# A change to a kernel

A Trainium2 kernel in raw Bass. Each change is traced through the code before it is run; then its result is given, and at the end why.

## The inputs

From the reference program:

~~~python
kernel_name = 'mk_hybrid_d2_jaxref_r8_e9b8e3'
~~~

The reference program's inputs, by name, type and shape:

~~~text
L0_attn_a_x: float32 [4, 1024, 128]
L0_attn_a_ln_gamma: float32 [128]
L0_attn_a_ln_beta: float32 [128]
L0_attn_a_W_up: float32 [128, 128]
L0_attn_a_b_up: float32 [128]
L0_attn_a_conv_w: float32 [64, 1, 3]
L0_attn_a_conv_b: float32 [64]
L0_attn_a_W_delta: float32 [64, 64]
L0_attn_a_b_delta: float32 [64]
L0_attn_a_W_B: float32 [64, 32]
L0_attn_a_W_C: float32 [64, 32]
L0_attn_a_A_log: float32 [64, 32]
L0_attn_a_D: float32 [64]
L0_attn_a_W_down: float32 [64, 128]
L0_attn_a_b_down: float32 [128]
L0_attn_b_W: float32 [128, 128]
L0_ffn_w_router: float32 [128]
L0_ffn_W_qkv: float32 [384, 128]
L0_ffn_W_out: float32 [128, 128]
L0_ffn_g1: float32 [128]
L0_ffn_g2: float32 [128]
L0_ffn_W1: float32 [341, 128]
L0_ffn_W2: float32 [341, 128]
L0_ffn_W3: float32 [128, 341]
L1_attn_a_WQ: float32 [128, 128]
L1_attn_a_WK: float32 [128, 128]
L1_attn_a_WV: float32 [128, 128]
L1_attn_a_WO: float32 [128, 128]
L1_attn_b_ln_g: float32 [128]
L1_attn_b_ln_b: float32 [128]
L1_attn_b_W_in: float32 [512, 128]
L1_attn_b_W_x: float32 [96, 256]
L1_attn_b_W_dt: float32 [256, 64]
L1_attn_b_b_dt: float32 [256]
L1_attn_b_W_out: float32 [128, 256]
L1_attn_b_conv_w: float32 [256, 1, 4]
L1_attn_b_conv_b: float32 [256]
L1_attn_b_A_log: float32 [256, 16]
L1_attn_b_D_param: float32 [256]
L1_attn_b_alpha: float32 [1]
L1_ffn_wqkv: float32 [2, 128, 1536]
L1_ffn_q_scale: float32 [2, 64]
L1_ffn_k_scale: float32 [2, 64]
L1_ffn_wo: float32 [2, 512, 128]
L1_ffn_ln_g: float32 [2, 128]
L1_ffn_ln_b: float32 [2, 128]
L1_ffn_w1: float32 [2, 128, 682]
L1_ffn_b1: float32 [2, 682]
L1_ffn_w2: float32 [2, 341, 128]
L1_ffn_b2: float32 [2, 128]
~~~

## The kernel

This version passes the check below. Parts that the changes do not touch are left out, as marked.

~~~python
from contextlib import ExitStack
import numpy as np
import concourse.bass as bass
from concourse import mybir
F32 = mybir.dt.float32
BF16 = mybir.dt.bfloat16
U32 = mybir.dt.uint32
ALU = mybir.AluOpType
ACT = mybir.ActivationFunctionType
AX_X = mybir.AxisListType.X
P = 128
D = 128
BATCH, SEQ = 4, 1024
TOK = BATCH * SEQ
TILES = TOK // P
# ... lines 16 to 21 left out
        self.sem, self.base = sem, 0
    def at(self, n):
        return self.base + n
# ... lines 25 to 28 left out
def layernorm(k, second_eps=None, pool_first=None, sp_first=None):
    nc = k.nc
    EPS = 1e-5
    X = k.X
    stats, moments, factor = (k.count(n) for n in ("ln_stats", "ln_moments", "ln_factor"))
    STEPS = 4 if second_eps is None else 9
    with ExitStack() as mem:
        def sb(name, shape):
            return mem.enter_context(nc.sbuf_tensor(k.name("ln_" + name), [P, TILES] + shape, F32))
        ST, MV = sb("stats", [6]), sb("moments", [2])
        VAR, RSTD, VAR2, RSTD2, LESS, SHIFT = (sb(n, []) for n in ("var", "rstd", "var2", "rstd2", "less", "shift"))
        block = mem.enter_context(nc.Block())
        def row(r, q):
            return r[:, TPB * q:TPB * (q + 1)]
        def tiles(q):
            return range(TPB * q, TPB * (q + 1))
        def of_act(t):
            return second_eps is None and t % 2 == 1
        @block.vector
        def _(dve):
            def aggregate(q):
                dve.wait_ge(stats.sem, stats.at(q + 1))
                for t in tiles(q):
                    mv = dve.bn_aggr(MV[:, t, :], ST[:, t, :])
                mv.then_inc(moments.sem, 1)
            for q in range(BATCH):
                for t in tiles(q):
                    st = dve.bn_stats(ST[:, t, :], X[:, t, :])
                st.then_inc(stats.sem, 1)
                if q:
                    aggregate(q - 1)
            aggregate(BATCH - 1)
            for q in range(BATCH):
                dve.wait_ge(factor.sem, factor.at(STEPS * q + 2))
                for t in tiles(q):
                    if not of_act(t):
                        dve.tensor_scalar(k.Zpad[:, k.zindex(t), :], X[:, t, :], MV[:, t, 0:1], RSTD[:, t:t + 1], ALU.subtract, ALU.mult)
        @block.sync
        def _(sp):
            if sp_first:
                sp_first(sp)
        @block.scalar
        def _(act):
            for q in range(BATCH):
                act.wait_ge(factor.sem, factor.at(STEPS * (q + 1)))
                for t in tiles(q):
                    if second_eps is not None:
                        act.activation(k.ZZ[:, t, :], X[:, t, :], ACT.Identity, scale=RSTD2[:, t:t + 1], bias=SHIFT[:, t:t + 1])
                    elif of_act(t):
                        act.activation(k.Zpad[:, k.zindex(t), :], X[:, t, :], ACT.Identity, scale=RSTD[:, t:t + 1], bias=SHIFT[:, t:t + 1])
        @block.gpsimd
        def _(pool):
            half = k.minus_half[:, 0:TPB]
            if pool_first:
                pool_first(pool)
            for q in range(BATCH):
                s = STEPS * q
                var = MV[:, TPB * q:TPB * (q + 1), 1]
                pool.wait_ge(moments.sem, moments.at(q + 1))
                pool.tensor_scalar(row(VAR, q), var, 1.0, EPS, ALU.mult, ALU.add).then_inc(factor.sem, 1)
                pool.wait_ge(factor.sem, factor.at(s + 1))
                pool.tensor_tensor(row(RSTD, q), row(VAR, q), half, ALU.pow).then_inc(factor.sem, 1)
                if second_eps is not None:
                    pool.wait_ge(factor.sem, factor.at(s + 2))
                    pool.tensor_tensor(row(VAR, q), var, row(RSTD, q), ALU.mult).then_inc(factor.sem, 1)
                    pool.wait_ge(factor.sem, factor.at(s + 3))
                    pool.tensor_tensor(row(VAR2, q), row(VAR, q), row(RSTD, q), ALU.mult).then_inc(factor.sem, 1)
                    pool.wait_ge(factor.sem, factor.at(s + 4))
                    pool.tensor_scalar(row(VAR, q), row(VAR2, q), 1.0, second_eps, ALU.mult, ALU.add).then_inc(factor.sem, 1)
                    pool.wait_ge(factor.sem, factor.at(s + 5))
                    pool.tensor_tensor(row(VAR2, q), row(VAR, q), half, ALU.pow).then_inc(factor.sem, 1)
                    pool.wait_ge(factor.sem, factor.at(s + 6))
                    pool.tensor_tensor(row(RSTD2, q), row(VAR2, q), row(RSTD, q), ALU.mult).then_inc(factor.sem, 1)
                pool.tensor_scalar(row(LESS, q), MV[:, TPB * q:TPB * (q + 1), 0], -1.0, 0.0, ALU.mult, ALU.add).then_inc(factor.sem, 1)
                pool.wait_ge(factor.sem, factor.at(s + STEPS - 1))
                pool.tensor_tensor(row(SHIFT, q), row(LESS, q), row(RSTD if second_eps is None else RSTD2, q), ALU.mult).then_inc(factor.sem, 1)
    for s in (stats, moments):
        s.passed(BATCH)
    factor.passed(STEPS * BATCH)
def scan(k, batches, halves_n, delta, du, parts, rows, stored, sel, a_col, fold, diag, u, out, gate, spare):
    nc = k.nc
    J, U = 16, 4
    M = fold.shape[1]
# ... lines 112 to 118 stand in the diff
    with ExitStack() as mem:
        b_lane = k.arena[4].rearrange("p (s t) -> p s t", t=SEQ)
# ... lines 121 to 126 stand in the diff
        def two(first):
            return k.psum[:, first * BANK:(first + 2) * BANK]
        def decay(s):
            return two(4 * (s % 2))
        def ahead(o, j, n):
            if isinstance(j, int) and j + n >= J:
                return (o + 1, j + n - J) if o + 1 < len(runs) else None
            return o, j + n
        def steps(eng, body, begin=None):
            for o in range(len(runs)):
                if begin:
                    begin(o)
                with eng.Fori(0, J // U - 2) as jj:
                    for s in range(U):
                        body(o, jj * U + s, s)
                for j in range(J - 2 * U, J):
                    body(o, j, j % U)
        @block.sync
        def _(sp):
            for s in credited:
                sp.sem_inc(s.sem, U)
            sp.wait_ge(*stored)
            def body(o, j, s):
                sp.wait_ge(input_up.sem, input_up.at(o * J + j - U + 1))
                for place, source in rows(runs[o][0], j):
                    sp.dma_start(b_lane[place, s % U, :], source).then_inc(lane_in[s % U].sem, 16)
            steps(sp, body)
        @block.tensor
# ... lines 155 to 160 stand in the diff
            def begin(o):
                b, hf = runs[o]
                pe.wait_ge(y_taken.sem, y_taken.at(o))
                for c in range(2):
                    pe.matmul(bank[6 + c][0:M, :], diag(hf), u(b, hf, c), start=True, stop=False, skip_group_check=True)
            def body(o, j, s):
# ... lines 167 to 172 stand in the diff
                mm.then_inc(summed.sem, 1)
            spread_c(0, 0)
            steps(pe, body, begin)
        @block.scalar
        def _(act):
            def decay_of(o, j, s):
# ... lines 179 to 197 stand in the diff
            def scan_step(o, j, s):
                i = o * J + j
                dve.wait_ge(decay_up.sem, decay_up.at(i + 1))
                dve.wait_ge(input_up.sem, input_up.at(i + 1))
                dve.tensor_tensor_scan(state[s % U], decay(s), inputs[:, s % 2], 0.0, ALU.mult, ALU.add).then_inc(
                    scanned.sem, 1)
            def take(o):
                b, hf = runs[o]
                dve.wait_ge(summed.sem, summed.at((o + 1) * J))
                dve.tensor_tensor(out(b, hf), two(6)[0:M, :], gate(b, hf), ALU.mult).then_inc(y_taken.sem, 1)
            def body(o, j, s):
                i = o * J + j
                if ahead(o, j, 1):
                    scan_step(*ahead(o, j, 1), s + 1)
# ... lines 212 to 223 stand in the diff
        s.passed(n * J // U * 16 * pieces)
def mamba_small(k):
    nc, w = k.nc, k.w
    DI, NS, KC = 64, 32, 3
    layernorm(k, second_eps=1e-5, sp_first=k.load_first)
    first_weights(k)
    A = k.arena
    FT = A[1]
    LEFT = k.arena_wide[:, 0:BATCH * (SEQ + KC - 1)].rearrange("p (b t) -> p b t", b=BATCH)
    R = A[3][0:DI].rearrange("p (b t) -> p b t", b=BATCH)
    DELTA = A[1].rearrange("p (b t) -> p b t", b=BATCH)
    U = A[0].rearrange("p (b t) -> p b t", b=BATCH)
    DU = A[2].rearrange("p (b t) -> p b t", b=BATCH)
    TMP = A[4].rearrange("p (s t) -> p s t", t=SEQ)
    PARTS = A[5].bitcast(BF16)[:, 0:BATCH * SEQ].rearrange("p (b t) -> p b t", b=BATCH)
    NPART = 3 * NS
    bank, psum = k.bank, k.psum
    def two(first):
        return psum[:, first * BANK:(first + 2) * BANK]
    names = ("turned", "normed", "left_up", "right_up", "left", "right", "conv", "u", "residual")
    turned, normed, left_up, right_up, left, right, conv, u_up, resid = cs = [k.count("m1_" + n) for n in names]
    mem = ExitStack()
    selt = mem.enter_context(nc.sbuf_tensor("m1_sel", [NPART, 16 * P], BF16))
    loaded, later = k.count("m1_sel_in"), k.count("later")
    with nc.Block() as block:
        @block.sync
        def _(sp):
            sp.dma_start(selt[:, :], k.dram["c_sel1"]).then_inc(loaded.sem, 16)
            k.load_later(sp, later)
            sp.wait_ge(loaded.sem, loaded.at(16))
        @block.tensor
        def _(pe):
            for b in range(BATCH):
                if b:
                    pe.wait_ge(normed.sem, normed.at(b))
                for j in range(TPB):
                    mm = pe.transpose(bank[j // 4][:, P * (j % 4):P * (j % 4 + 1)], k.ZZ[:, b * TPB + j, :], k.ident)
                mm.then_inc(turned.sem, 1)
                pe.wait_ge(normed.sem, normed.at(b + 1))
                if b:
                    pe.wait_ge(left.sem, left.at(b + 1))
                for c in range(2):
                    mm = pe.matmul(bank[2 + c], w["up_left2"], FT[:, b * SEQ + c * BANK:][:, 0:BANK], start=True, stop=True)
                mm.then_inc(left_up.sem, 1)
                if b:
                    pe.wait_ge(right.sem, right.at(b))
                for c in range(2):
                    mm = pe.matmul(bank[4 + c][0:DI, :], w["W_up"][:, DI:2 * DI], FT[:, b * SEQ + c * BANK:][:, 0:BANK],
                                   start=True, stop=True)
                mm.then_inc(right_up.sem, 1)
        @block.vector
        def _(dve):
            dve.memset(LEFT[:, :, 0:KC - 1], 0.0).then_inc(left.sem, 1)
            for b in range(BATCH):
                dve.wait_ge(turned.sem, turned.at(b + 1))
                dve.tensor_scalar(FT[:, b * SEQ:(b + 1) * SEQ], two(0), w["ln_gamma"], w["ln_beta"], ALU.mult,
                                  ALU.add).then_inc(normed.sem, 1)
                dve.wait_ge(left_up.sem, left_up.at(b + 1))
                dve.tensor_scalar(LEFT[:, b, KC - 1:], two(2), w["b_left2"], None, ALU.add).then_inc(left.sem, 1)
                dve.wait_ge(left.sem, left.at(b + 2))
                if b >= 2:
                    dve.wait_ge(u_up.sem, u_up.at(b - 1))
                acc = TMP[:, b % 2]
                dve.tensor_scalar(acc, LEFT[:, b, 0:SEQ], w["conv_w2"][:, 0:1], None, ALU.mult).then_inc(conv.sem, 1)
                for tap in range(1, KC):
                    dve.wait_ge(conv.sem, conv.at(KC * b + tap))
                    dve.scalar_tensor_tensor(out=acc, in0=LEFT[:, b, tap:tap + SEQ], scalar=w["conv_w2"][:, tap:tap + 1],
                                             in1=acc, op0=ALU.mult, op1=ALU.add).then_inc(conv.sem, 1)
        @block.scalar
        def _(act):
            for b in range(BATCH):
                act.wait_ge(right_up.sem, right_up.at(b + 1))
                act.activation(R[:, b, :], two(4)[0:DI, :], ACT.Silu, bias=w["b_right"]).then_inc(right.sem, 1)
                act.wait_ge(conv.sem, conv.at(KC * (b + 1)))
                act.activation(U[:, b, :], TMP[:, b % 2], ACT.Silu, bias=w["conv_b2"]).then_inc(u_up.sem, 1)
        @block.gpsimd
        def _(pool):
            bias = w["b_down_row"].unsqueeze(1).broadcast_to([P, TPB, D])
            for b in range(BATCH):
                pool.tensor_tensor(k.zpart(b), k.zpart(b), bias, ALU.add).then_inc(resid.sem, 1)
# ... lines 304 to 306 left out
    names = ("d_up", "b_up", "c_up", "soft", "d_taken", "first", "rest", "mid", "parts", "delta", "b_taken", "b_stored")
    d_up, b_up, c_up, soft, d_taken, first, rest, mid, done, delta_up, b_taken, b_stored = [k.count("m1p_" + n) for n in names]
    kept = nc.dram_tensor("scan_rows_small", (BATCH, NS, SEQ), F32).ap()
    ROWS = [k.zpart(b).rearrange("p j d -> p (j d)")[0:NS] for b in range(BATCH)]
    with nc.Block() as block:
# ... lines 312 to 318 left out
        def _(pe):
            for b in range(BATCH):
# ... lines 321 to 323 left out
                for c in range(2):
                    mm = pe.matmul(bank[c], w["delta2"], U[0:DI, b, c * BANK:(c + 1) * BANK], start=True, stop=True)
# ... lines 326 to 328 left out
                for c in range(2):
                    mm = pe.matmul(bank[2 + c][0:NS, :], w["bc3"][:, 0, 0:NS], U[0:DI, b, c * BANK:(c + 1) * BANK],
# ... lines 331 to 334 left out
                for c in range(2):
                    mm = pe.matmul(bank[4 + c][0:NPART, :], w["bc3"][:, 1, :], U[0:DI, b, c * BANK:(c + 1) * BANK],
                                   start=True, stop=True)
                mm.then_inc(c_up.sem, 1)
        @block.scalar
        def _(act):
            for b in range(BATCH):
# ... lines 342 to 345 left out
                act.activation(t, two(0), ACT.Abs, bias=w["b_delta2"]).then_inc(soft.sem, 1)
# ... lines 347 to 349 left out
                act.activation(ROWS[b], two(2)[0:NS, :], ACT.Copy).then_inc(b_taken.sem, 1)
                act.wait_ge(c_up.sem, c_up.at(b + 1))
                act.activation(PARTS[0:NPART, b, :], two(4)[0:NPART, :], ACT.Copy).then_inc(first.sem, 1)
# ... lines 353 to 358 left out
        def _(dve):
            for b in range(BATCH):
                dve.wait_ge(soft.sem, soft.at(3 * b + 1))
                dve.tensor_scalar(DELTA[:, b, :], two(0), w["b_delta2"], 0.0, ALU.add, ALU.max).then_inc(d_taken.sem, 1)
# ... lines 363 to 365 left out
                dve.tensor_tensor(TMP[0:NPART, 2 + b % 2, :], two(4)[0:NPART, :], PARTS[0:NPART, b, :],
# ... lines 367 to 374 left out
        def _(pool):
            for b in range(BATCH):
                pool.wait_ge(delta_up.sem, delta_up.at(b + 1))
                pool.tensor_tensor(DU[:, b, :], DELTA[:, b, :], U[:, b, :], ALU.mult)
    later_weights(k)
    scan(k, BATCH, 1, lambda b, hf: DELTA[:, b, :], lambda b, hf: DU[:, b, :],
# ... lines 381 to 385 left out
         lambda b, hf, c: U[:, b, c * BANK:(c + 1) * BANK], lambda b, hf: R[:, b, :], lambda b, hf: R[:, b, :],
         [k.zpart(b).rearrange("p j d -> p (j d)") for b in range(2)])
    mem.close()
    project_back(k, [R.rearrange("p b t -> p (b t)")], [w["W_down"]])
def project_back(k, sources, weights, batches=range(BATCH), scale=None):
    nc = k.nc
    up, added = k.count("back_up"), k.count("back_added")
# ... lines 393 to 417 left out
def mamba_large(k):
    nc, w, bank, psum = k.nc, k.w, k.bank, k.psum
# ... lines 420 to 425 left out
    turned, normed, resid = k.count("m7_turned"), k.count("m7_normed"), k.count("m7_residual")
# ... lines 427 to 446 left out
    U, DELTA, DU, R = (quad(k.arena[n]) for n in (0, 1, 2, 3))
# ... lines 448 to 452 left out
    stored = k.count("m7_stored")
    def two(first):
        return psum[:, first * BANK:(first + 2) * BANK]
    with ExitStack() as mem:
        selt = mem.enter_context(nc.sbuf_tensor("m7_sel", [NPART, NS * P], BF16))
        loaded = k.count("m7_sel_in")
# ... lines 459 to 463 left out
        for pair in range(BATCH // PAIR):
            channels(k, pair, two, FT, LEFT, U, R, TMP, HV, KC, PAIR)
            deltas(k, two, U, DELTA, DU, TMP, REST, PARTS, HV, PAIR, RANK, GAP, NPART, NS,
                   kept[pair * PAIR:(pair + 1) * PAIR], stored)
            scan(k, PAIR, HV, lambda b, hf: DELTA[:, hf, b, :], lambda b, hf: DU[:, hf, b, :],
# ... lines 469 to 472 left out
                 lambda hf: w["D7"][:, hf, :], lambda b, hf, c: U[:, hf, b, c * BANK:(c + 1) * BANK],
# ... lines 474 to 477 left out
def channels(k, pair, two, FT, LEFT, U, R, TMP, HV, KC, PAIR):
    nc, w, bank = k.nc, k.w, k.bank
    left_up, right_up, left, right, conv = cs = [k.count("m7c_" + n) for n in ("left_up", "right_up", "left", "right", "conv")]
    with nc.Block() as block:
# ... lines 482 to 494 left out
        def _(dve):
            dve.memset(LEFT[:, :, :, 0:KC - 1], 0.0).then_inc(left.sem, 1)
            for b in range(PAIR):
                for hf in range(HV):
                    n = b * HV + hf
                    dve.wait_ge(left_up.sem, left_up.at(n + 1))
                    dve.tensor_copy(LEFT[:, hf, b, KC - 1:], two(2 * hf)).then_inc(left.sem, 1)
# ... lines 502 to 509 left out
        def _(act):
            for b in range(PAIR):
                for hf in range(HV):
                    act.wait_ge(right_up.sem, right_up.at(b * HV + hf + 1))
                    act.activation(R[:, hf, b, :], two(4 + 2 * hf), ACT.Silu).then_inc(right.sem, 1)
                for hf in range(HV):
                    act.wait_ge(conv.sem, conv.at(KC * (b * HV + hf + 1)))
                    act.activation(U[:, hf, b, :], TMP[:, hf, b, :], ACT.Silu, bias=w["conv7_b"][:, hf:hf + 1])
# ... lines 518 to 521 left out
def deltas(k, two, U, DELTA, DU, TMP, REST, PARTS, HV, PAIR, RANK, GAP, NPART, NS, kept, stored):
    nc, w, bank = k.nc, k.w, k.bank
    names = ("t_up", "dt", "d_up", "b_up", "c_up", "size", "decay", "log", "d_taken", "first", "rest", "mid", "parts", "delta", "b_taken")
    (t_up, dt_in, d_up, b_up, c_up, size, decay, log, d_taken, first, rest, mid, done, delta_up,
     b_taken) = [k.count("m7d_" + n) for n in names]
    DT = REST[0:RANK, 2:2 + PAIR, :]
    ROWS = REST[0:NS, 4:4 + PAIR, :]
    with nc.Block() as block:
# ... lines 530 to 535 left out
        def _(pe):
            def part_b(b):
                if b:
                    pe.wait_ge(b_taken.sem, b_taken.at(b))
                for c in range(2):
                    for hf in range(HV):
                        mm = pe.matmul(bank[2 + c][0:NS, :], w["bc7"][:, 0, hf, 0:NS],
                                       U[:, hf, b, c * BANK:(c + 1) * BANK], start=hf == 0, stop=hf == HV - 1)
                mm.then_inc(b_up.sem, 1)
            def part_c(b):
                if b:
                    pe.wait_ge(rest.sem, rest.at(b))
                for c in range(2):
                    for hf in range(HV):
                        mm = pe.matmul(bank[4 + c][0:NPART, :], w["bc7"][:, 1, hf, :],
                                       U[:, hf, b, c * BANK:(c + 1) * BANK], start=hf == 0, stop=hf == HV - 1)
                mm.then_inc(c_up.sem, 1)
            for b in range(PAIR):
# ... lines 554 to 556 left out
                for c in range(2):
                    for hf in range(HV):
                        mm = pe.matmul(bank[c][0:RANK, :], w["w7_dtin"][:, hf, :], U[:, hf, b, c * BANK:(c + 1) * BANK],
# ... lines 560 to 573 left out
        def _(act):
            def take_b(b):
                act.wait_ge(b_up.sem, b_up.at(b + 1))
                act.activation(ROWS[:, b, :], two(2)[0:NS, :], ACT.Copy).then_inc(b_taken.sem, 1)
            def first_part(b):
                act.wait_ge(c_up.sem, c_up.at(b + 1))
                act.activation(PARTS[0:NPART, b, :], two(4)[0:NPART, :], ACT.Copy).then_inc(first.sem, 1)
# ... lines 581 to 584 left out
            for b in range(PAIR):
                take_b(b)
                for hf in range(HV):
                    act.wait_ge(d_up.sem, d_up.at(HV * b + hf + 1))
                    act.activation(TMP[:, hf, b, :], two(6 * hf), ACT.Abs, bias=w["b7_dt"][:, hf:hf + 1]).then_inc(size.sem, 1)
# ... lines 590 to 598 left out
        def _(dve):
            def take_dt(b):
                dve.wait_ge(t_up.sem, t_up.at(b + 1))
                dve.tensor_copy(DT[:, b, :], two(0)[0:RANK, :]).then_inc(dt_in.sem, 1)
            def leave(b):
                dve.wait_ge(first.sem, first.at(b + 1))
                dve.tensor_tensor(REST[0:NPART, b, :], two(4)[0:NPART, :], PARTS[0:NPART, b, :],
# ... lines 606 to 611 left out
            for b in range(PAIR):
                for hf in range(HV):
                    n = HV * b + hf
                    dve.wait_ge(size.sem, size.at(n + 1))
                    dve.tensor_scalar(DELTA[:, hf, b, :], two(6 * hf), w["b7_dt"][:, hf:hf + 1], 0.0, ALU.add,
# ... lines 617 to 627 left out
        def _(pool):
            for b in range(PAIR):
                for hf in range(HV):
                    pool.wait_ge(delta_up.sem, delta_up.at(HV * b + hf + 1))
                    pool.tensor_tensor(DU[:, hf, b, :], DELTA[:, hf, b, :], U[:, hf, b, :], ALU.mult)
    for s in (t_up, dt_in, b_up, c_up, b_taken, first, rest, mid, done):
# ... lines 634 to 643 left out
def turn_stream(k, into, stride, lead):
    nc, bank = k.nc, k.bank
    turned, taken = k.count("turned"), k.count("turned_taken")
    with nc.Block() as block:
# ... lines 648 to 653 left out
        def take(eng, copy, b):
            eng.wait_ge(turned.sem, turned.at(b + 1))
            copy(into[:, b * stride + lead:b * stride + lead + SEQ], k.psum[:, 2 * b * BANK:(2 * b + 2) * BANK])
# ... lines 657 to 661 left out
        def _(act):
            for b in range(1, BATCH, 2):
                take(act, act.copy, b)
    turned.passed(BATCH)
def band_attention(k):
    nc, w, bank = k.nc, k.w, k.bank
# ... lines 668 to 672 left out
    qw, q_up, scores, peak, probs, pt, pts, o_up, inverse, relu, added, cleared, resid = [k.count("band_" + n) for n in names]
    credited = (q_up, pts, relu, added, pt, o_up, inverse)
    with ExitStack() as mem:
        def sb(name, shape, dt=F32):
            return mem.enter_context(nc.sbuf_tensor("band_" + name, shape, dt))
# ... lines 678 to 681 left out
        with nc.Block() as block:
            @block.sync
            def _(sp):
                sp.dma_start(mask[:, :, :], k.dram["c_band"].rearrange("p (j c) -> p j c", j=TPB)).then_inc(cleared.sem, 16)
                for s in credited:
# ... lines 687 to 692 left out
        for s in credited:
# ... lines 694 to 704 left out
        with nc.Block() as block:
# ... lines 706 to 745 left out
            def _(act):
                def copy_q(i, s):
                    act.wait_ge(qw.sem, qw.at(i + 1))
                    act.copy(Q[:, s, :], bank[s][:, 0:P]).then_inc(q_up.sem, 1)
# ... lines 750 to 797 left out
def causal_attention(k):
    nc, w, bank = k.nc, k.w, k.bank
# ... lines 800 to 824 left out
    (qk_up, first, second, left, third, v_up, v_in, cleared, fed, s1_up, s1_free, s2_up, probs, pv, vs_in, o_in, sums_out,
     inverse, sums_in, peak, split, zeroed) = [k.count("causal_" + n) for n in names]
    written = [[k.count(f"causal_written{m}{b}") for b in range(BATCH)] for m in range(2)]
    loaded = [k.count(f"causal_loaded{s}") for s in range(SLOTS)]
    peaks_in = [k.count(f"causal_peaks_in{s}") for s in range(SLOTS)]
    with ExitStack() as mem:
        def sb(name, shape, dt=F32):
            return mem.enter_context(nc.sbuf_tensor("causal_" + name, shape, dt))
# ... lines 833 to 852 left out
        with nc.Block() as block:
# ... lines 854 to 912 left out
            def _(act):
                def part_two(i):
                    c, m = CH[i]
                    act.wait_ge(left.sem, left.at(i + 1))
                    act.copy(parts[c // 2 % 2][:, m, 1, (c % 2) * BANK:][:, 0:BANK], REST[:, i % 2, :]).then_inc(second.sem, 1)
                for i, (c, m) in enumerate(CH):
# ... lines 919 to 921 left out
                    act.copy(parts[c // 2 % 2][:, m, 0, (c % 2) * BANK:][:, 0:BANK], bank[i % 4]).then_inc(first.sem, 1)
# ... lines 923 to 945 left out
        second_units, after = [], {}
# ... lines 947 to 981 left out
        def rounds(eng, body):
            body(0, 0, False, 2, 0, 0)
            with eng.Fori(0, BATCH - 1) as b:
                for j in range(1, GROUPS + 1):
                    body(b * GROUPS + j, j % SLOTS, True, 2, b, j - 1)
            for r in range((BATCH - 1) * GROUPS + 1, ROUNDS):
                body(r, r % SLOTS, True, min(2, ROUNDS - 1 - r), BATCH - 1, r - 1 - (BATCH - 1) * GROUPS)
        with nc.Block() as block:
            @block.sync
            def _(sp):
# ... lines 992 to 1009 left out
                def body(r, s, before, more, b, g):
                    if before:
                        invert(r - 1)
                    if more:
                        maxima(r + 1, (s + 1) % SLOTS)
                    if not before:
                        sp.wait_ge(fed.sem, fed.at(1))
                        sp.dma_start(QK[PEAK:PEAK + PARTS, 3, 1, :], k.dram["c_ones"]).then_inc(loaded[3].sem, 16)
                        load_round(sp, 3, 3)
                    if before and (not isinstance(r, int) or r + 3 < ROUNDS):
                        sp.wait_ge(s2_up.sem, s2_up.at(r * N2))
                        load_round(sp, r + 3, (s + 3) % SLOTS)
                rounds(sp, body)
                invert(ROUNDS - 1)
            @block.gpsimd
            def _(pool):
                def split_maxima(r, n, s, count):
                    pool.wait_ge(s1_free.sem, s1_free.at(n + 1))
                    if count is not None:
                        pool.wait_ge(*count)
# ... lines 1030 to 1046 left out
                def body(r, s, before, more, b, g):
                    steps = ring_steps(before, more)
                    start = ring_start(r) if before else SHORT + LEAD
                    values(r)
                    if before and (not isinstance(r, int) or r + 3 < ROUNDS):
                        pool.wait_ge(s2_up.sem, s2_up.at(r * N2))
                        pool.wait_ge(vs_in.sem, vs_in.at(r + 1))
                        pool.sem_inc(fed.sem, 1)
                        pool.memset(QK[PEAK:PEAK + PARTS, (s + 3) % SLOTS, 0, :], 0.0).then_inc(zeroed.sem, 1)
                        pool.wait_ge(zeroed.sem, zeroed.at(r))
                    else:
                        pool.wait_ge(vs_in.sem, vs_in.at(r + 1))
                    if more:
                        turn = b + 1 + (1 if s == 0 and before else 0)
                        split_maxima(r + 1, start + steps.index(("turn", 0)), s, (peaks_in[s].sem, peaks_in[s].at(turn * 16 * PARTS)))
                rounds(pool, body)
            @block.tensor
            def _(pe):
# ... lines 1065 to 1139 left out
                def body(r, s, before, more, b, g):
                    steps = ring_steps(before, more)
                    start = ring_start(r) if before else SHORT + LEAD
                    fill = b + 1 + (1 if s == 0 and before else 0)
                    pe.wait_ge(peaks_in[s].sem, peaks_in[s].at(fill * 16 * PARTS))
                    done, spent = 0, 0
                    for kind, at, half, cost in items:
                        if kind == "second":
                            second(at, r, s)
                        elif at < TPB - 2:
                            values(at, half, r)
                        elif before:
                            values(at, half, r - 1)
                        spent += cost
                        goal = len(steps) * spent // whole if more else len(steps) * max(0, spent - start_of_end) // (whole - start_of_end)
                        while done < goal:
                            if steps[done] == soon[0]:
                                feed(r + 2, (s + 2) % SLOTS, b + 1 + (1 if s + 2 >= SLOTS or (s == 0 and before) else 0))
                            ring_step(steps[done], start + done, r, s, g)
                            done += 1
                rounds(pe, body)
# ... lines 1161 to 1165 left out
            def _(act):
                def outputs(r):
# ... lines 1168 to 1170 left out
                    act.copy(OT, k.psum[:, 6 * BANK:8 * BANK]).then_inc(o_in.sem, 1)
                def body(r, s, before, more, b, g):
                    for i, (kt, heads, size) in enumerate(second_units):
                        act.wait_ge(s2_up.sem, s2_up.at(r * N2 + i + 1))
                        if i == 0 or kt and after[kt - 1] == i:
                            act.wait_ge(pv.sem, pv.at(r * TPB + kt - 1))
                        base = (2 + 2 * (i % 2)) * BANK
                        if size > BANK:
                            place, into = k.psum[:, base + kt * P:base + 2 * BANK], PT[:, kt % 2, heads[0], kt * P:SEQ]
                        else:
                            stride = 2 * BANK // len(heads) if size > P else P
                            place = k.psum[:, base:base + len(heads) * stride].rearrange("p (h t) -> p h t", t=stride)[:, :, stride - size:]
                            into = PT[:, kt % 2, heads[0]:heads[0] + len(heads), kt * P:SEQ]
                        act.activation(into, place, ACT.Exp, scale=SCALE).then_inc(probs.sem, 1)
                        if i == 2 and before:
                            outputs(r - 1)
                rounds(act, body)
                outputs(ROUNDS - 1)
            @block.vector
            def _(dve):
# ... lines 1191 to 1217 left out
                def body(r, s, before, more, b, g):
                    start = ring_start(r) if before else SHORT + LEAD
                    for n, step in enumerate(ring_steps(before, more)):
                        if before and n == (INVERSE_AT if more else 0):
                            invert(r - 1)
                        ring_step(step, start + n, r, b, g)
                rounds(dve, body)
# ... lines 1225 to 1242 left out
def local_tables(k, sp):
    d, loaded = k.dram, k.count("local_tables")
# ... lines 1245 to 1261 left out
def local_attention(k, depth):
    nc, bank, psum = k.nc, k.bank, k.psum
# ... lines 1264 to 1266 left out
    A = k.arena
# ... lines 1268 to 1270 left out
    (zs_in, ht_up, ht_in, qkv_up, raw_in, v_in, sq_in, ss_in, ab_in, rn_in, rot, tr_up, qkt, kt_in, s_up, peak, probs, pt_up, pt_a, pt_b,
     pv_up, o_in, ot_in, y_up, added, ready, ready2, held) = [k.count("local_" + n) for n in names]
# ... lines 1273 to 1295 left out
    credited = (ht_in, v_in, qkt, kt_in, added, ot_in, pt_a, pt_b, ht_up, tr_up, rot, ab_in, s_up, pv_up, probs, pt_up, o_in, y_up,
                raw_in, ss_in, sq_in, zs_in, qkv_up, rn_in)
    CREDIT = RING = 4
    with nc.Block() as block:
        @block.sync
        def _(sp):
            for s in credited:
# ... lines 1303 to 1318 left out
    for s in credited:
# ... lines 1320 to 1333 left out
    with nc.Block() as block:
# ... lines 1335 to 1429 left out
        def _(act):
            def copy_h(i, s):
                act.wait_ge(ht_up.sem, ht_up.at(i + 1))
                act.wait_ge(qkv_up.sem, qkv_up.at(i - 1))
                act.copy(HT[:, s, :], bank[7][:, 0:P]).then_inc(ht_in.sem, 1)
            def take(i, s):
                act.wait_ge(qkv_up.sem, qkv_up.at(i + 1))
                act.wait_ge(ab_in.sem, ab_in.at(i - 1))
                act.copy(RAW[:, s, :], psum[:, 0:2 * BANK]).then_inc(raw_in.sem, 1)
            def take_v(i):
                act.wait_ge(pv_up.sem, pv_up.at(i - 2))
                act.sem_inc(held.sem, 1)
                act.copy(V[:, i % 4, :], bank[2]).then_inc(v_in.sem, 1)
# ... lines 1443 to 1446 left out
            def copy_k(i, s):
# ... lines 1448 to 1450 left out
                act.copy(KT[:, s, :, WIN:], keys)
                act.copy(KT[:, 1 - s, :, 0:WIN], keys[:, :, P - WIN:P]).then_inc(kt_in.sem, 1)
# ... lines 1453 to 1467 left out
            def step(i, s4, ahead, before):
# ... lines 1469 to 1476 left out
                act.copy(PT[:, 0:4].rearrange("p r n t -> p (r n t)"), psum[:, 3 * BANK:5 * BANK]).then_inc(pt_a.sem, 1)
# ... lines 1478 to 1482 left out
                act.copy(PT[:, 4:8].rearrange("p r n t -> p (r n t)"), psum[:, 5 * BANK:7 * BANK]).then_inc(pt_b.sem, 1)
# ... lines 1484 to 1619 left out
def gated_units(k, depth):
    nc, bank, w = k.nc, k.bank, k.layers[depth]
# ... lines 1622 to 1627 left out
    A = k.arena
# ... lines 1629 to 1638 left out
    h_up, stats, moments, rstd, hn, t_up, hnt, ag_up, gelu, prod, y_up, added, held = [k.count("units_" + n) for n in names]
    credited = (hn, hnt, prod, gelu, y_up, added, t_up, ag_up, h_up, rstd, moments, stats)
    CREDIT = 8
    for s in credited:
# ... lines 1643 to 1652 left out
    with nc.Block() as block:
        @block.sync
        def _(sp):
            for s in credited:
# ... lines 1657 to 1776 left out
def routed_ffn(k):
    nc, w, bank, psum = k.nc, k.w, k.bank, k.psum
# ... lines 1779 to 1787 left out
    A = k.arena
# ... lines 1789 to 1798 left out
    at = [0]
# ... lines 1800 to 1819 left out
    c = {n: k.count("route_" + n) for n in names}
# ... lines 1821 to 1825 left out
    with nc.Block() as block:
# ... lines 1827 to 1926 left out
        def _(act):
            wait(act, "routed", 1)
            inc(act.copy(SCORE[:, 0, :], psum[0:BATCH, 0:SEQ]), "score")
            for t in range(T):
                wait(act, "hott_up", t + 1)
                inc(act.copy(HOTT[:, t].rearrange("p j r -> p (j r)"), psum[:, (4 + 2 * t) * BANK:(6 + 2 * t) * BANK]), "hott")
# ... lines 1933 to 1938 left out
            inc(act.copy(KT, bank[4][:, 0:N]), "qk")
            wait(act, "v_up", 1)
            inc(act.copy(V.rearrange("p b d -> p (b d)"), bank[5][0:CAP, :]), "v")
# ... lines 1942 to 1945 left out
            for b in range(BATCH):
                wait(act, "pt_up", b + 1)
                first = 4 + 2 * (b % 2)
                inc(act.copy(PT[:, b].rearrange("p c r -> p (c r)"), psum[0:CAP, first * BANK:(first + 2) * BANK]), "pt")
# ... lines 1950 to 2041 left out
def load(k):
    nc, d, w = k.nc, k.dram, k.w
    loads = []
    def keep(name, shape, *pairs, dt=F32):
        t = k.mem.enter_context(nc.sbuf_tensor("w_" + name, list(shape), dt))
# ... lines 2047 to 2088 left out
    loaded = k.count("loaded")
# ... lines 2090 to 2111 left out
    if 1 not in STAGES:
        later = k.count("later")
# ... lines 2114 to 2120 left out
def first_weights(k):
    nc, w = k.nc, k.w
    a_exp = k.count("a_exp")
# ... lines 2124 to 2133 left out
def later_weights(k):
    nc, w = k.nc, k.w
    if 7 in STAGES:
        a_exp = k.count("a7_exp")
# ... lines 2138 to 2148 left out
def store(k):
    stored = k.count("stored")
# ... lines 2151 to 2160 left out
def keep_later(k, keep, loads, col):
# ... lines 2162 to 2164 left out
    at = [0]
# ... lines 2166 to 2225 left out
    if {6, 8} & set(STAGES):
        HID = d["L1_ffn_w2"].shape[1]
        k.layers = [{}, {}]
        k.layers_in = Count(k.mem.enter_context(k.nc.semaphore("layers_in")))
# ... lines 2230 to 2236 left out
def turn_weights(k):
    nc, w = k.nc, k.w
    up, out, clear = k.count("turn_up"), k.count("turn_out"), k.count("turn_clear")
# ... lines 2240 to 2269 left out
def more_constants(c, f32, bf16, eye):
    row = np.arange(96)
    state = np.where(row % 32 < 16, row % 32, -1)
    c["c_sel7"] = bf16(np.repeat(state[:, None] == np.arange(16)[None], P, axis=1))
    more_constants_attention(c, bf16)
def more_constants_attention(c, bf16):
# ... lines 2276 to 2300 left out
    c["c_rope"] = rope.astype(f32).reshape(2, 2, TPB, P, HD).transpose(3, 2, 0, 1, 4).reshape(P, -1).copy()
# ... lines 2302 to 2309 left out
def build(nc, dram, out):
# ... lines 2311 to 2313 left out
    with ExitStack() as mem:
        k.mem = mem
        def count(name):
            if name not in counts:
                sem = free.pop() if free else mem.enter_context(nc.semaphore(name))
                counts[name] = Count(sem)
            return counts[name]
# ... lines 2321 to 2338 left out
        def name(base):
            made[0] += 1
            return f"{base}_{made[0]}"
        k.count, k.name = count, name
        X = mem.enter_context(nc.sbuf_tensor("X", [P, TILES, D], F32))
        Zpad = mem.enter_context(nc.sbuf_tensor("Z", [P, TILES + BATCH + 1, D], F32))
# ... lines 2345 to 2348 left out
        big = mem.enter_context(nc.sbuf_tensor("arena", [P, 6 * TOK + 16], F32))
# ... lines 2350 to 2352 left out
        k.arena6 = mem.enter_context(nc.sbuf_tensor("arena6", [P, 6 * SEQ], F32))[:, :]
        k.ZZ = k.arena[0].rearrange("p (t d) -> p t d", d=D)
        psum = mem.enter_context(nc.psum_tensor("psum", [P, 8 * BANK], F32))
        k.psum = psum[:, :]
        k.bank = [psum[:, i * BANK:(i + 1) * BANK] for i in range(8)]
# ... lines 2358 to 2396 left out
~~~

## The check

Each version is built for the chip and then run in the instruction-level simulator with its race detector on. The run must end, and the outputs must be finite and agree with the reference within bounds. A version can fail by a data race, a semaphore race, a deadlock, NaN or inf, wrong values, a read of memory that it has not written, or a refusal by the build. The simulator fills memory that was never written with NaN and refuses most reads of bytes that still belong to an earlier tile. The race detector takes semaphore waits and drains, with what follows from them, as order. Queue order serves between TensorE's matmuls and transposes, except in the row-tile case below; on another engine it does not order a compute instruction's write after an earlier compute instruction's read, whatever the distance. It also counts as data races, when nothing orders them, two engines on one PSUM bank and 32-partition quadrant, reads included; two matmuls from different row tiles of one tiling mode into one bank and quadrant; and two Pool instructions in which different Q7 cores both read or both write the same 16 partitions, the cores being counted from each operand's start partition. A wait on an engine's compute instruction covers its earlier compute instructions. Most reads of SBUF or PSUM bytes last written under another tensor's name are refused, padding included.

## Change 1, to the kernel above

~~~diff
--- before.py
+++ after.py
@@ -112,7 +112,9 @@
     c_up, decay_up, input_up, scanned, weighted, summed, y_taken = [
         k.count("scan_" + n) for n in ("c_up", "decay_up", "input_up", "scanned", "weighted", "summed", "y_taken")]
     lane_in = [k.count(f"scan_lane_in{s}") for s in range(U)]
-    credited = (input_up, scanned, weighted, summed, y_taken)
+    c_kept, weighted_rest = k.count("scan_c_kept"), k.count("scan_weighted_rest")
+    credited = (input_up, scanned, weighted, weighted_rest, c_kept, summed, y_taken)
+    MAIN = 3 * SEQ // 4
     for s in credited:
         s.passed(U)
     runs = [(b, hf) for b in range(batches) for hf in range(halves_n)]
@@ -121,6 +123,7 @@
         ring2 = k.arena6.rearrange("p (r s t) -> p r s t", r=3, t=SEQ)
         inputs, weight = ring2[:, 0], ring2[:, 2]
         state = [ring2[:, 1, 0], ring2[:, 1, 1]] + spare
+        c_rest = mem.enter_context(nc.sbuf_tensor(k.name("scan_c_rest"), [P, 2, SEQ - MAIN], F32))
         bank = k.bank
         pieces = len(rows(0, 0))
         block = mem.enter_context(nc.Block())
@@ -155,6 +158,7 @@
         def _(pe):
             def spread_c(o, j):
                 pe.wait_ge(weighted.sem, weighted.at(o * J + j))
+                pe.wait_ge(c_kept.sem, c_kept.at(o * J + j))
                 for c in range(2):
                     mm = pe.matmul(bank[2 + c], sel(j), parts(runs[o][0], c), start=True, stop=True)
                 mm.then_inc(c_up.sem, 1)
@@ -167,6 +171,7 @@
                 pe.wait_ge(weighted.sem, weighted.at(o * J + j + 1))
                 if ahead(o, j, 1):
                     spread_c(*ahead(o, j, 1))
+                pe.wait_ge(weighted_rest.sem, weighted_rest.at(o * J + j + 1))
                 for c in range(2):
                     mm = pe.matmul(bank[6 + c][0:M, :], fold, weight[:, s % 2, c * BANK:(c + 1) * BANK], start=False,
                                    stop=isinstance(j, int) and j == J - 1, skip_group_check=True)
@@ -179,19 +184,39 @@
                 b, hf = runs[o]
                 act.wait_ge(scanned.sem, scanned.at(o * J + j - 1))
                 act.activation(decay(s), delta(b, hf), ACT.Exp, scale=a_col(hf, j)).then_inc(decay_up.sem, 1)
+            def keep_c(o, j, s):
+                act.wait_ge(c_up.sem, c_up.at(o * J + j + 1))
+                act.wait_ge(weighted_rest.sem, weighted_rest.at(o * J + j - 1))
+                act.copy(c_rest[:, s % 2], two(2)[:, MAIN:SEQ]).then_inc(c_kept.sem, 1)
             def body(o, j, s):
+                if ahead(o, j, 1):
+                    keep_c(*ahead(o, j, 1), s + 1)
                 if ahead(o, j, 2):
                     decay_of(*ahead(o, j, 2), s)
             for j in range(2):
                 decay_of(0, j, j)
+            keep_c(0, 0, 0)
             steps(act, body)
         @block.gpsimd
         def _(pool):
-            def body(o, j, s):
+            def weigh_rest(o, j, s):
+                i = o * J + j
+                pool.wait_ge(scanned.sem, scanned.at(i + 1))
+                pool.wait_ge(c_kept.sem, c_kept.at(i + 1))
+                pool.wait_ge(summed.sem, summed.at(i - 1))
+                pool.tensor_tensor(weight[:, s % 2, MAIN:SEQ], state[s % U][:, MAIN:SEQ], c_rest[:, s % 2], ALU.mult).then_inc(
+                    weighted_rest.sem, 1)
+            def product(o, j, s):
                 i = o * J + j
                 pool.wait_ge(lane_in[s % U].sem, lane_in[s % U].at((i - s % U + U) * (16 * pieces // U)))
                 pool.wait_ge(scanned.sem, scanned.at(i - 1))
                 pool.tensor_tensor(inputs[:, s % 2], b_lane[:, s % U], du(*runs[o]), ALU.mult).then_inc(input_up.sem, 1)
+            def body(o, j, s):
+                if ahead(o, j, 2):
+                    product(*ahead(o, j, 2), s + 2)
+                weigh_rest(o, j, s)
+            for j in range(2):
+                product(0, j, j)
             steps(pool, body)
         @block.vector
         def _(dve):
@@ -212,12 +237,13 @@
                 dve.wait_ge(scanned.sem, scanned.at(i + 1))
                 dve.wait_ge(c_up.sem, c_up.at(i + 1))
                 dve.wait_ge(summed.sem, summed.at(i - 1))
-                dve.tensor_tensor(weight[:, s % 2], state[s % U], two(2), ALU.mult).then_inc(weighted.sem, 1)
+                dve.tensor_tensor(weight[:, s % 2, 0:MAIN], state[s % U][:, 0:MAIN], two(2)[:, 0:MAIN], ALU.mult).then_inc(
+                    weighted.sem, 1)
             scan_step(0, 0, 0)
             steps(dve, body, lambda o: take(o - 1) if o else None)
             take(len(runs) - 1)
     n = len(runs)
-    for s in (c_up, decay_up, input_up, scanned, weighted, summed):
+    for s in (c_up, decay_up, input_up, scanned, weighted, weighted_rest, c_kept, summed):
         s.passed(n * J)
     y_taken.passed(n)
     for s in lane_in:
~~~

### Trace

1. Hunks of the diff, all inside `scan` (J = 16, U = 4, SEQ = 1024, i = o*J + j).
- Hunk 1: new counts `c_kept` and `weighted_rest`, both added to `credited`; `MAIN = 768`.
- Hunk 2: new SBUF tensor `c_rest` of shape [128, 2, 256] in F32.
- Hunk 3: `spread_c` on TensorE also waits `c_kept.at(i)` before it writes banks 2 and 3.
- Hunk 4: the TensorE body waits `weighted_rest.at(i + 1)` before the fold matmuls into banks 6 and 7.
- Hunk 5: ScalarE gains `keep_c`, a copy of `two(2)[:, 768:1024]` into `c_rest[:, s % 2]`, issued one step ahead. Pool's body splits into `product`, two steps ahead, and `weigh_rest`, which writes `weight[:, s % 2, 768:1024]`.
- Hunk 6: VectorE's multiply narrows to columns 0:768 of `weight`, `state` and `two(2)`.
- Hunk 6, at its end: the two new counts join the final `passed(n * J)`.

2. Meaning of the counts. Each credited count gets `sem_inc(s.sem, U)` from the sync engine and `s.passed(U)`, so `at(n)` means n real increments, and `at(-1)` is met by the credit. `c_up` and `decay_up` carry no credit. Per `scan` call, `c_kept` is incremented by `keep_c(0, 0, 0)` and once per body with `ahead(o, j, 1)`: n*J in total. `weighted_rest` is incremented once per Pool body: n*J. Both agree with `passed(n * J)`. The body of `passed` is among the lines left out.

3. Columns against banks. The matmul `bank[2 + c]` with c in 0, 1 covers the SEQ columns, so BANK = 512 F32 columns, one 2 KiB bank. `two(2)` is `psum[:, 2*BANK:4*BANK]`.
- Columns 0:512 of `two(2)` lie in bank 2, columns 512:1024 in bank 3.
- VectorE reads `two(2)[:, 0:768]`: all of bank 2 and columns 0:256 of bank 3.
- ScalarE reads `two(2)[:, 768:1024]`: columns 256:512 of bank 3.
- Both slices take all 128 partitions, so all four quadrants.
The columns are disjoint, but bank 3 now has two reading engines.

4. Does anything order those two reads of bank 3? Step i = 0:
- TensorE: `spread_c(0, 0)` waits `weighted.at(0)` and `c_kept.at(0)`, both met by the credit, writes banks 2 and 3, and raises `c_up` to 1.
- ScalarE: after `decay_of(0, 0, 0)` and `decay_of(0, 1, 1)` comes `keep_c(0, 0, 0)`, waiting `c_up.at(1)` and `weighted_rest.at(-1)`. Neither comes from VectorE's multiply.
- VectorE: `scan_step(0, 0, 0)` waits `decay_up.at(1)` and `input_up.at(1)`; the body's `scan_step(0, 1, 1)` waits `decay_up.at(2)` and `input_up.at(2)`; the multiply waits `scanned.at(1)`, `c_up.at(1)` and `summed.at(-1)`.
- `decay_up.at(2)` is the second `decay_of`, which stands before `keep_c(0, 0, 0)` in ScalarE's stream, so it does not cover the copy. `input_up.at(2)` is Pool's `product(0, 1, 1)`, which waits only on `lane_in` and `scanned.at(0)`.
- VectorE never waits on `c_kept`, and ScalarE never waits on `weighted`.
At i = 0 the copy and the multiply both follow `c_up` = 1 with no order between them.

5. Middle and last trips. For i = 5 ScalarE's stream is body 4: `keep_c(5)`, then `decay_of(6)`. VectorE's body 5 runs `scan_step(6)` first, which waits `decay_up.at(7)`, the increment of `decay_of(6)`. A wait on an engine's compute instruction covers its earlier compute instructions, so `keep_c(5)` is ordered before `scan_step(6)`; the multiply of step 5 is issued behind that wait. The same chain holds from i = 1 on (`keep_c(1)`, then `decay_of(2)`, waited as `decay_up.at(3)`). At the last step, i = nJ - 1, there is no `scan_step` ahead and no `decay_of` after `keep_c(nJ - 1)`: body nJ - 2 has `ahead(o, j, 2)` None. The multiply waits `summed.at(nJ - 2)`, the fold of step nJ - 3, which follows `weighted_rest.at(nJ - 2)` and so `c_kept.at(nJ - 2)`, two copies short. The first and the last step of every `scan` call are left unordered.

6. Is an unordered pair of reads a fault? The Trainium skill, page "PSUM — Partial Sum Buffer", states that any two different engines on one bank and 32-partition quadrant collide, a ScalarE read with a VectorE read included, even at disjoint columns. The check counts the same case as a data race. The pair at i = 0 of the first `scan` call, in `mamba_small`, meets this definition on bank 3.

7. Banks 2 and 3 against TensorE's overwrite. `spread_c(i)` waits `weighted.at(i)`, VectorE's multiply of step i - 1, and `c_kept.at(i)`, the copy of step i - 1. Both readers are finished before the write; this suspicion is closed by hunk 3.

8. `c_rest`. Slot i % 2 is written by `keep_c(i)` and read by `weigh_rest(i)` after `c_kept.at(i + 1)`, so it is written under its own name first. The overwrite at i = 2 waits `weighted_rest.at(1)`, the read at step 0 of the same slot. Slot parity: s + 1 = 4 gives slot 0, and the matching Pool body has s = 0. Pool reads only SBUF here, which is legal; ScalarE may read PSUM. The growth is 2 KiB a partition and the total cannot be formed from the printed lines.

9. `weight` and `state`. Pool's write to columns 768:1024 waits `summed.at(i - 1)`, the fold of step i - 2 on that slot, and the fold of step i waits `weighted_rest.at(i + 1)`. The ring of `state` has four slots: `scan_step(4)` overwrites the slot Pool read at step 0. It waits `input_up.at(5)`, `product(4)`, issued in Pool's body 2 after `weigh_rest(0)` and `weigh_rest(1)`, so the wait covers the read. All Pool operands start at partition 0, so each core keeps its own partitions.

10. Deadlock? Pool's body i runs `product(i + 2)`, waiting `scanned.at(i + 1)` and the lane load, then `weigh_rest(i)`. The load for step i + 2 waits `input_up.at(i - 1)`, long met. `keep_c(i + 1)` needs `spread_c(i + 1)`, which needs `weighted.at(i + 1)` and `c_kept.at(i + 1)`. The multiply of step i sits behind `scan_step(i + 1)`, which needs `decay_of(i + 1)`, issued after `keep_c(i)`, and `product(i + 1)` from Pool's body i - 1. Followed back, these waits lead to earlier steps, so no cycle forms. For `product(4)` with s + 2 = 4 the lane target is (4 - 0 + 4) * 4 * pieces = 32 * pieces, the second load of lane 0, as required.

11. Weighing. The waits for `c_rest`, `weight`, `state` and the overwrite of banks 2 and 3 close, and the counts balance. One fault remains and it does not depend on timing for the detector: at step 0 of the first `scan`, `act.copy(c_rest[:, 0], two(2)[:, 768:1024])` and VectorE's read of `two(2)[:, 0:768]` touch bank 3 on the same quadrants with no wait between them. The forecast is a data race reported as a PSUM bank conflict, before any values are compared.

Verdict before the run: it fails with a data race (chance of passing: 5 in 100).

### Result

The version failed with a data race.

~~~text
PsumBankConflict: PSUM bank conflict (core 0): DVE READ(psum) and the earlier Activation READ(psum) both use PSUM bank 3, partitions 0-31, and nothing orders them: the earlier instruction is Activation instruction #73 and engine DVE is only synchronized with Activation instructions through #72.
Prior Instruction I-1954 : ACT TensorCopy wait:S[scan_weighted_rest]>=3 out=[dt.float32@scan_c_rest_9_set:[[512, 128], [1, 256]]] in=[dt.float32@psum_set+1792:[[4096, 128], [1, 256]]]  update:S[scan_c_kept]++1
Current Instruction I-2834 : DVE TensorTensor wait:S[scan_summed]>=R[DVE_tmp_2831] out=[dt.float32@arena6_set+4096:[[6144, 128], [1, 768]]] in=[dt.float32@arena6_set+2048:[[6144, 128], [1, 768]], dt.float32@psum_set+1024:[[4096, 128], [1, 768]]] op=AluOpType.mult  update:S[scan_weighted]++1
~~~

## Trying a fix

Step 4 found this fault. Activation #73 is `keep_c(0, 0, 0)`: its `>=3` is `at(-1)` over the credit, and 1792 is 1024 + 768. #72 is `decay_of(0, 1, 1)`. The DVE multiply needs the missing wait on `c_kept`, which also covers each call's last step.

~~~diff
--- before.py
+++ after.py
@@ -238,4 +238,5 @@
                 dve.wait_ge(c_up.sem, c_up.at(i + 1))
                 dve.wait_ge(summed.sem, summed.at(i - 1))
+                dve.wait_ge(c_kept.sem, c_kept.at(i + 1))
                 dve.tensor_tensor(weight[:, s % 2, 0:MAIN], state[s % U][:, 0:MAIN], two(2)[:, 0:MAIN], ALU.mult).then_inc(
                     weighted.sem, 1)
~~~

The wait puts the copy of step i before the multiply of step i, and `spread_c` already keeps the next copy behind that multiply. `keep_c(i)` needs only `c_up.at(i + 1)`, `weighted_rest.at(i - 1)` and earlier decays, none behind this multiply, so no cycle forms. No count or tensor changes. The remaining risk is a later fault that the early stop hid, in `mamba_large` or at a run boundary; recounting found none. Chance of passing: 92 in 100.

The patched version passed the check.

The run confirms that `c_kept.at(i + 1)` before the multiply removes the reported conflict and builds no deadlock; the version was not run on a chip. The wait cures the fault with real order. It gives up the overlap of copy and multiply only at each call's first and last step, since the chain of step 5 already ordered the others. The `c_up` wait kept beside it is now implied. A cut at a bank boundary, `MAIN = SEQ // 2`, would be another place, with a larger share for Pool; it was not tried.

## Why change 1 failed

The rule is in the check and in the Trainium skill, "PSUM — Partial Sum Buffer": two engines on one bank and quadrant collide, reads and disjoint columns included. That page reports an error status and mostly wrong data when such reads overlap, so a chip is at risk too. Before change 1, VectorE was the only reader of these banks in `scan`, and `spread_c` waited for its multiply before writing them again.

The trace in hindsight. Step 4 decided it, on the bank arithmetic of step 3. Step 5's "two copies short" is right for the chain it names, which reaches `c_kept.at(nJ - 2)`. It is not the nearest chain: the multiply's `c_up.at(nJ)` follows `spread_c(nJ - 1)`, which waits `c_kept.at(nJ - 1)`, one copy short. The last copy was unordered either way. No run reported that second pair by itself; the patched version orders it as well, because its wait stands before every multiply. BANK = 512 was inferred in step 3, and the read offset in the message confirms it. The SBUF total left open in step 8 is settled: the version built. The pass also bears out the closures of steps 7 to 10.

To carry over. When a PSUM read is split by columns between two engines, map each slice to banks; if the cut falls inside a bank and the two engines share a 32-partition quadrant, trace a wait from one reader to the other on the first, middle and last trips, since a chain through look-ahead work can be missing at the ends.
